# A change to a kernel

A Trainium2 kernel in Tile for eight cores. Each change is traced through the code before it is run; then its result is given, and at the end why.

## The inputs

From the reference program:

~~~python
kernel_name = 'mk_macaron_d1_jaxref_r8_b66e17'
~~~

The reference program's inputs, by name, type and shape, before any split over the cores:

~~~text
L0_attn_x: bfloat16 [4, 512, 128]
L0_attn_ln1_g: bfloat16 [128]
L0_attn_ln1_b: bfloat16 [128]
L0_attn_wq: bfloat16 [128, 128]
L0_attn_wk: bfloat16 [128, 128]
L0_attn_wv: bfloat16 [128, 128]
L0_attn_wo: bfloat16 [128, 128]
L0_attn_ln2_g: bfloat16 [128]
L0_attn_ln2_b: bfloat16 [128]
L0_attn_w1: bfloat16 [128, 512]
L0_attn_w2: bfloat16 [512, 128]
L0_ffn_router_W: bfloat16 [128, 8]
L0_ffn_router_b: bfloat16 [8]
L0_ffn_W1: bfloat16 [8, 128, 512]
L0_ffn_b1: bfloat16 [8, 512]
L0_ffn_W2: bfloat16 [8, 512, 128]
L0_ffn_b2: bfloat16 [8, 128]
~~~

## The kernel

This version passes the check below. Parts that the changes do not touch are left out, as marked.

~~~python
from concourse import mybir, bass
from concourse.libnrt import PhysicalAddress, logical_to_physical_core_id, get_dma_mask_from_physical
BF = mybir.dt.bfloat16
F32 = mybir.dt.float32
U32 = mybir.dt.uint32
I8 = mybir.dt.int8
ALU = mybir.AluOpType
ACT = mybir.ActivationFunctionType
AX = mybir.AxisListType
POOL = mybir.EngineType.Pool
D, E, FF, H, T = 128, 8, 512, 16, 128
EPS = 1e-5
EPS2 = EPS * EPS / (1.0 + EPS)
PIECES = [(0, 256), (256, 128), (384, 128)]
STT = ["f00", "f01", "a0", "a1", "b0", "b1", "f10", "f11"]
EPS6 = 9.98377799987793e-07
LN2 = 0.6931471805599453
PE = mybir.EngineType.PE
TURNED = (1,)
MODE = "AADADADD"
FOURS, LATE = [[0, 1, 2, 3], [4, 5, 6, 7]], [[0, 1, 2, 3], [4, 5], [6], [7]]
GROUPS = {"00": FOURS, "01": LATE, "10": FOURS, "11": LATE}
DSET = [e for e in range(8) if MODE[e] == "D"]
def input_shard_spec():
    return {"L0_attn_x": ("core_a", ("core_b", "hbm"), None)}
def _phys(arm, rank):
    lg = arm.logical - arm.logical % 8 + rank
    return logical_to_physical_core_id(lg, arm.node_id_4, trn_type="TRN2")
def _transfer(src, dst, core, mask, sem):
    pa = PhysicalAddress.from_phys(core)
    return bass.RemoteDMATransfer(
        dma_engine_mask=mask, srcs=[src],
        dsts=[bass.Dst(dst, rid=pa.rid, pnc=pa.pnc, write_sem=sem.sem)])
def send_group(cc, arm, src, dst, ranks, sem, per):
    ps = _phys(arm, arm.logical % 8)
    taken, out = 0, []
    for r in ranks:
        pd = _phys(arm, r)
        free = get_dma_mask_from_physical(ps, pd) & ~taken
        mine = [e for e in range(16) if free >> e & 1][:per]
        assert len(mine) == per
        m = sum(1 << e for e in mine)
        taken |= m
        out.append(_transfer(src, dst, pd, m, sem))
    cc.remote_dma_fused(out)
def send_home(cc, arm, src, own, at, sem):
    r = arm.logical % 8
    ps, pd = _phys(arm, r), _phys(arm, 0)
    if r == 0:
        cc.remote_dma_fused([_transfer(src[k], at(0, k), ps, m, sem) for k, m in enumerate((0x00FF, 0xFF00))])
        return
    legal = [e for e in range(16) if get_dma_mask_from_physical(ps, pd) >> e & 1]
    home = [sum(1 << legal[(4 * r + 2 * k + i) % len(legal)] for i in (0, 1)) for k in range(2)]
    cc.remote_dma_fused([_transfer(src[k], at(r, k), pd, home[k], sem) for k in range(2)] +
                        [_transfer(src[0], own(0), ps, 0xFFFF & ~sum(home), sem)])
    for i in range(1, 3):
        cc.remote_dma_fused([_transfer(src[0], own(i), ps, 0xFFFF, sem)])
PE_NS = 0.52
def pe(n, cols):
    return n * max(cols * PE_NS, 26)
def dve(n, src="p", acc=1.0):
    return ((62 if src == "p" else 66) + n / acc) / 0.96
def act(n, src="p", ptr=0):
    return ((61 if src == "p" else 112) + n) / 1.2 + 93 * ptr
LAT = {("D", "D"): 127, ("D", "P"): 175, ("D", "G"): 155, ("D", "A"): 150,
# ... lines 66 to 69 left out
    def __init__(self, alts, deps, alloc, uses, bonus):
        self.alts, self.deps, self.alloc, self.uses, self.bonus = alts, deps, alloc, uses, bonus
        self.outs, self.extra, self.after, self.shared = [], 0, 0, False
        self.eng = self.fn = self.start = self.end = None
class Sched:
    CAP = {"z": 5, "s": 5, "y": 4, "m": 2, "a": 4}
    LONG, LONG_CAP = "yma", 7
    def __init__(self, n):
        self.free = [(0.0, b) for b in range(n)]
        self.held = dict.fromkeys(self.CAP, 0)
        self.ops, self.made, self.bonus, self.names = [], {}, 0, {}
        self.bank_of, self.users, self.cls, self.last = {}, {}, {}, {}
    def at(self, token, ns):
        self.made[token] = ns
    def alias(self, token, *others):
        all_ = []
        for t in (token, *others):
            m = self.made.get(t, [])
            all_ += m if isinstance(m, list) else [m]
        self.made[token] = all_
    def op(self, alts, rd=(), wr=(), alloc=None, cls=None, uses=(), extra=0):
        deps = []
        for t in rd:
            m = self.made[t]
            deps += m if isinstance(m, list) else [m]
        o = Op(alts, [d for d in deps if isinstance(d, Op)], alloc, list(uses), self.bonus)
        o.after = max([d for d in deps if not isinstance(d, Op)], default=0)
        o.extra = extra
        for d in o.deps:
            d.outs.append(o)
        for t in wr:
            self.made[t] = o
        if alloc:
            self.cls[alloc] = cls
            o.uses.append(alloc)
        for u in o.uses:
            self.users.setdefault(u, []).append(o)
        n = self.names[wr[0]] = self.names.get(wr[0], 0) + 1
        o.name = wr[0] + "'" * (n - 1)
        self.ops.append(o)
        return o
    def ranks(self):
        for o in reversed(self.ops):
            own = min(a[1] for a in o.alts) + o.extra
            o.path = own + max([d.path + 160 for d in o.outs], default=0)
            o.bonus = max([o.bonus] + [d.bonus for d in o.outs if not d.shared])
            o.base = -(o.path + o.bonus)
    def run(self, order="", hold=False):
# ... lines 118 to 130 left out
        def ready(o, e):
            r = o.after
            for d in o.deps:
                if d.end is None:
                    return None
                r = max(r, d.end + d.extra + LAT[d.eng, e])
# ... lines 137 to 140 left out
            if o.alloc:
                c = self.cls[o.alloc]
                if not self.free or self.held[c] >= self.CAP[c] or (
                        c in self.LONG and sum(self.held[k] for k in self.LONG) >= self.LONG_CAP):
                    return None
                r = max(r, min(self.free)[0])
                if len(self.free) == 1 and any(w.rank < o.rank and all(d.end is not None for d in w.deps)
                                               for w in wants):
                    return None
            return r
        while left:
            nxt = []
            for e in "PDAG":
                if clock[e] > t + 1e-6:
                    nxt.append(clock[e])
                    continue
                best, soon = None, []
                for o in left:
                    mine = [a for a in o.alts if a[0] == e]
                    if not mine:
                        continue
                    r = ready(o, e)
                    if r is None:
                        continue
                    if r > t + 1e-6:
                        nxt.append(r)
                        if len(o.alts) == 1:
                            soon.append((r, o.rank))
                        continue
                    if len(o.alts) > 1 and any(
                            a[0] != e and max(clock[a[0]], ready(o, a[0])) + a[1] < t + mine[0][1] - 1 for a in o.alts):
                        nxt.append(t + 20)
                        continue
                    if best is None or o.rank < best[0].rank:
                        best = (o, mine[0])
                if best and not (hold and any(w < best[0].rank and r < t + 0.6 * best[1][1] for r, w in soon)):
                    o, a = best
                    o.eng, o.fn, o.start, o.end = e, a[2], t, t + a[1]
                    clock[e] = o.end
                    left.remove(o)
                    nxt.append(o.end)
                    if o.alloc:
                        b = min(self.free)
# ... lines 184 to 187 left out
                    for u in o.uses:
                        self.last[u] = (e, o.end)
                        if all(x.end is not None for x in self.users[u]):
                            self.held[self.cls[u]] -= 1
                            self.free.append((max(x.end for x in self.users[u]) + 150, self.bank_of[u]))
            later = [n for n in nxt if n > t + 1e-6]
            if left:
# ... lines 195 to 198 left out
    def keep_warm(self, fn, first, gap=330, ns=270):
        held = []
        for name, b in self.bank_of.items():
            us = self.users[name]
            held.append((b, min(u.start for u in us) - 50, max(u.end for u in us) + 150))
        pes = [o for o in self.ops if o.eng == "P"]
        new, t = [], first
        for o in pes + [None]:
            if o is None:
                break
            while t > 0 and o.start - t >= gap:
                ok = [b for b in range(8) if not any(h[0] == b and h[1] < t + ns and h[2] > t for h in held)]
                if ok:
                    d = Op([], [], None, [], 0)
                    d.eng, d.start, d.end, d.fn = "P", t, t + ns, (lambda b=ok[-1]: fn(b))
                    new.append(d)
                t += ns
            t = max(t, o.end)
        self.ops = sorted(self.ops + new, key=lambda o: o.start)
        return self.ops
def kernel(tc, ins, outs):
    nc = tc.nc
    x, out = ins["L0_attn_x"], outs[0]
    I = {k[3:]: v for k, v in ins.items()}
    V, A, G, P = nc.vector, nc.scalar, nc.gpsimd, nc.tensor
# ... lines 224 to 226 left out
    ):
        banks = [pp.tile([128, 512], F32, name=f"bank{i}") for i in range(8)]
        S = Sched(8)
        def sb(name, shape, dt=F32):
            return cp.tile(shape, dt, name=name)
        def bank(name, dt=F32):
            b = banks[S.bank_of[name]][:]
            return b if dt == F32 else b.bitcast(dt)
# ... lines 235 to 239 left out
        rb = sb("rb", [T, E], BF)
        b2n = sb("b2n", [128, D], BF)
        V.memset(b1n[:].bitcast(F32), 0.0)
        V.memset(b2n[:].bitcast(F32), 0.0)
        wqkv = sb("wqkv", [D, 3, D], BF)
        lnp = sb("lnp", [4, D], BF)
# ... lines 246 to 261 left out
        for k in range(0, E, 2):
            nc.sync.dma_start(out=w1[:, k:k + 2, :], in_=w1d[:, k:k + 2, :])
            if k == 0:
                A.dma_start(out=rb[:], in_=I["ffn_router_b"][None, :].broadcast_to([T, E]))
                A.dma_start(out=b2n[:E], in_=I["ffn_b2"][:, :])
            nc.sync.dma_start(out=w2[:, k:k + 2], in_=w2d[:, k:k + 2])
        for i, n in enumerate(("wk", "wv", "wq")):
# ... lines 269 to 279 left out
        for k in range(4):
            S.at(f"w1{k}", 3500 + 1600 * k)
            S.at(f"w2{k}", 4300 + 1600 * k)
        for n, ns in (("b1n", 3600), ("rw", 2600), ("rb", 4300), ("b2n", 5100), ("wqkv", 9700), ("lnp", 10300),
                      ("wo", 11200), ("aw1", 11800), ("aw2", 12200), ("w1r", 16500), ("rwp", 18000), ("rw0", 18000)):
            S.at(n, ns)
# ... lines 286 to 317 left out
        x0 = [sb(f"x0{t}", [T, 1]) for t in range(2)]
        pick = [sb(f"pick{t}", [T, D]) for t in range(2)]
        x3 = [sb(f"x3{t}", [T, D]) for t in range(2)]
        ve = [sb(f"ve{t}", [T, D + H], BF) for t in range(2)]
        with tc.manual_schedule():
# ... lines 323 to 340 left out
            for _ in range(7):
                P.matmul(banks[7][:], lhsT=junk[:, 0:128], rhs=junk[:], start=True, stop=True)
        seen = {}
        def passes(key, total, ap, pairs):
            for l, r in pairs:
                n = seen[key] = seen.get(key, 0) + 1
                P.matmul(ap, lhsT=l, rhs=r, start=n == 1, stop=n == total)
        def pe_op(n, cols, fn, **k):
            return S.op([("P", pe(n, cols), fn)], **k)
        def ve_op(ns, fn, **k):
            return S.op([("D", ns, fn)], **k)
        def copy_op(o, name, n, dt=F32, p=128, scale=None, **k):
            src = lambda: bank(name, dt)[:p, :n]
            return S.op([("D", dve(n, acc=2 if dt == BF else 1), lambda: V.tensor_copy(out=o, in_=src())),
                         ("A", act(n), lambda: A.copy(o, src()))], uses=[name], **k)
        def stats(key, src, tok, uses=()):
            st, mv = stt[:, STT.index(key), :], sb("mv" + key, [T, 2])
            ve_op(202, lambda: V.bn_stats(out=st[:, :6], in_=src()), rd=[tok] + (["mvf00"] if key == "f01" else []), wr=["st" + key], uses=uses)
            ve_op(75, lambda: V.bn_aggr(out=mv[:], in_=st), rd=["st" + key], wr=["mv" + key])
            return mv
        def rstd(key, mv, mvtok, more=None):
            r = sb("rs" + key, [T, 1])
            c = mv[:, 1:2]
            if more:
                c = sb("rc" + key, [T, 1])[:]
                ve_op(69, lambda: V.tensor_scalar(out=c, in0=mv[:, 1:2], scalar1=more, scalar2=None, op0=ALU.add),
                      rd=[mvtok], wr=["rc" + key])
            S.op([("G", 505, lambda: G.tensor_tensor(out=r[:], in0=c, in1=nhalf[:], op=ALU.pow))],
                 rd=["rc" + key if more else mvtok], wr=["rs" + key])
            return r
        def norm(key, src, tok, mv, mvtok, r, rtok, dt, pool=False, uses=(), o=None):
            c = 1 if o else 0
            o = o or sb("nrm" + key, [T, D], dt)
            f = lambda eng: lambda: eng.tensor_scalar(out=o[:, c:], in0=src()[:, c:], scalar1=mv[:, 0:1], scalar2=r[:],
                                                      op0=ALU.subtract, op1=ALU.mult)
            alts = [("D", 318 if dt == F32 or c else 223, f(V))] + ([("G", 763, f(G))] if pool else [])
            S.op(alts, rd=[tok, mvtok, rtok], wr=["nrm" + key], uses=uses)
            return o
        def transposed(key, src, tok):
            pe_op(1, 128, lambda: P.transpose(out=bank("T" + key, BF)[:, :128], in_=src[:], identity=ident[:]),
                  rd=[tok], wr=["T" + key], alloc="T" + key, cls="s")
        def gains(i, later):
            S.op([("D", 163, lambda: V.tensor_scalar(out=gc[i][:], in0=cen[:], scalar1=lnT[:, 2 * i:2 * i + 1],
                                                     scalar2=10.0 if i else (1.0 + EPS) ** -0.5,
                                                     op0=ALU.mult, op1=ALU.mult))], rd=["cen", "lnT0"] + later, wr=[f"gc{i}"])
            S.op([("G", 250, lambda: G.tensor_copy(out=bb[i][:], in_=lnT[:, 2 * i + 1:2 * i + 2].broadcast_to([128, 128])))],
                 rd=["lnT0"] + later, wr=[f"bb{i}"])
        def mlp_weights():
            gains(1, ["kvs0"])
            pe_op(1, 512, lambda: P.matmul(bank("aw1g")[:], lhsT=gc[1][:], rhs=aw1[:], start=True, stop=True),
                  rd=["gc1", "aw1"], wr=["aw1gP"], alloc="aw1g", cls="s")
            copy_op(aw1g[:], "aw1g", 512, rd=["aw1gP"], wr=["aw1g"])
            pe_op(1, 512, lambda: P.matmul(bank("bu")[:], lhsT=bb[1][:], rhs=aw1[:], start=True, stop=True),
                  rd=["bb1", "aw1"], wr=["buP"], alloc="bu", cls="s")
            S.op([("D", dve(512), lambda: V.tensor_scalar(out=bu10[:], in0=bank("bu"), scalar1=10.0, scalar2=None, op0=ALU.mult)),
                  ("A", act(512), lambda: A.activation(bu10[:], bank("bu"), ACT.Copy, scale=10.0))],
                 rd=["buP"], wr=["bu10"], uses=["bu"])
        def consts():
            S.bonus = 0
            def b1_t():
                for c in range(4):
                    P.transpose(out=bank("b1t", BF)[:, c * E:(c + 1) * E], in_=b1n[:E, c::4], identity=ident[:E, :E])
            pe_op(4, 32, b1_t, rd=["b1n"], wr=["b1tp"], alloc="b1t", cls="s")
            ve_op(98, lambda: V.tensor_copy(out=b1t[:].rearrange("p e c -> p c e"),
                                            in_=bank("b1t", BF)[:, :32].rearrange("p (c e) -> p c e", e=E)),
                  rd=["b1tp"], wr=["b1t"], uses=["b1t"])
            ve_op(85, lambda: V.tensor_scalar(out=nb1[:], in0=b1t[:], scalar1=-1.0, scalar2=None, op0=ALU.mult),
                  rd=["b1t"], wr=["nb1"])
            def late_ones():
                for tile_, v in ((oneb[:], 1.0), (one[:, 0, :], 1.0 / 128), (one[:, 1, :], 0.0), (one[:, 2, :], 1.0 / 128),
                                 (eps_row[:], 0.0),
                                 (eps_row[0:1], EPS6), (eps_row[32:33], 1e-6 - EPS6)):
                    G.memset(tile_, v)
            S.op([("G", 900, late_ones)], rd=["rsf01"], wr=["ones"])
            S.op([("G", 80, lambda: G.iota(iota8[:], pattern=[[1, E]], base=0, channel_multiplier=0))],
                 rd=["rsf01"], wr=["iota"])
            def head_mask():
                G.memset(hm[:], 1.0)
                G.affine_select(out=hm[:], in_=hm[:], compare_op=ALU.is_ge, fill=0.0,
                                base=0, pattern=[[-8, H]], channel_multiplier=1)
                G.affine_select(out=hm[:], in_=hm[:], compare_op=ALU.is_ge, fill=0.0,
                                base=7, pattern=[[8, H]], channel_multiplier=-1)
                for t in range(2):
                    G.memset(ve[t][:, D:], 1.0)
            S.op([("G", 750, head_mask)], rd=["rsf01"], wr=["hm"])
            S.op([("G", 260, lambda: G.tensor_copy(out=mask[:, 0:D].rearrange("p (h e) -> p h e", e=8),
                                                   in_=hm[:].unsqueeze(2).broadcast_to([128, H, 8])))], rd=["hm"], wr=["m0"])
            S.op([("G", 110, lambda: G.tensor_copy(out=mask[:, D:], in_=hm[:]))], rd=["m0"], wr=["mask"])
            pe_op(1, 128, lambda: P.transpose(out=bank("lnp", BF)[:, :4], in_=lnp[:], identity=ident[:4, :4]),
                  rd=["lnp"], wr=["lnpT"], alloc="lnp", cls="s")
            ve_op(69, lambda: V.tensor_copy(out=lnT[:], in_=bank("lnp", BF)[:, :4]), rd=["lnpT"], wr=["lnT0"], uses=["lnp"])
            S.op([("G", 250, lambda: G.tensor_copy(out=ident32[:], in_=ident[:]))], rd=["rsf01"], wr=["ident32"])
            S.op([("D", 102, lambda: V.tensor_scalar(out=cen[:], in0=ident[:], scalar1=-1.0 / D, scalar2=None,
                                                     op0=ALU.add))], rd=["nb1"], wr=["cen"])
            gains(0, [])
            flat = lambda t: t[:].rearrange("p a b -> p (a b)")
            def b_kvq():
                P.matmul(bank("bkvq")[:, :384], lhsT=oneb[:], rhs=flat(one), start=True, stop=False)
                P.matmul(bank("bkvq")[:, :384], lhsT=bb[0][:], rhs=flat(wqkv), start=False, stop=True)
            pe_op(1, 384, lambda: P.matmul(bank("wkvq")[:, :384], lhsT=gc[0][:], rhs=flat(wqkv), start=True, stop=True),
                  rd=["gc0", "wqkv"], wr=["wkvqP"], alloc="wkvq", cls="s")
            copy_op(flat(wkvq), "wkvq", 384, rd=["wkvqP"], wr=["wkvq"])
            pe_op(2, 384, b_kvq, rd=["bb0", "wqkv", "ones"], wr=["bkvqP"], alloc="bkvq", cls="s")
            copy_op(flat(bkvq), "bkvq", 384, rd=["bkvqP"], wr=["bkvq"])
        def ffn2_weights():
            for e in range(E):
                for f in range(2):
                    at = slice(f * 256, f * 256 + 256)
                    sub = lambda eng, e=e, at=at: eng.tensor_tensor(out=w1p[:, e, at], in0=w1[:, e, at], in1=w1r[:, e, at], op=ALU.subtract)
                    S.op([("D", 202, lambda sub=sub: sub(V)), ("G", 623, lambda sub=sub: sub(G))], rd=["w1r", f"w1{e // 2}"],
                         wr=[f"w1s{e}{f}"])
            for k in range(0, E, 2):
                S.op([("G", 10, lambda k=k: nc.sync.dma_start(out=w1p[0:1, k:k + 2], in_=I["ffn_b1"][k:k + 2].unsqueeze(0)))],
                     rd=[f"w1s{e}{f}" for e in range(k, k + 2) for f in range(2)], wr=[f"w1p{k}"], extra=2300)
        def ffn_in(t, src, tok, w, uses=()):
            q = f"{w}{t}"
            mv = stats("f" + q, src, tok, uses)
            r = rstd("f" + q, mv, "mvf" + q)
            xn = norm("f" + q, src, tok, mv, "mvf" + q, r, "rsf" + q, BF, uses=uses,
                      o=xn1[t] if w else None)
            if w:
                S.op([("D", 190, lambda: V.tensor_scalar(out=x0[t][:], in0=x3[t][:, 0:1], scalar1=mv[:, 0:1], scalar2=r[:],
                                                        op0=ALU.subtract, op1=ALU.mult)),
                      ("G", 339, lambda: G.tensor_scalar(out=x0[t][:], in0=x3[t][:, 0:1], scalar1=mv[:, 0:1], scalar2=r[:],
                                                         op0=ALU.subtract, op1=ALU.mult))],
                     rd=[f"x3s_{t}", "mvf" + q, "rsf" + q], wr=["x0" + q])
            if w:
                transposed("f" + q, xn, "nrmf" + q)
            else:
                pe_op(1, 128, lambda: P.matmul(bank("Tf" + q)[:, :128], lhsT=xn[:], rhs=perm[:], start=True, stop=True),
                      rd=["nrmf" + q], wr=["Tf" + q], alloc="Tf" + q, cls="s")
            xT = sb("xT" + q, [D, T], BF)
            copy_op(xT[:], "Tf" + q, 128, BF if w else F32, rd=["Tf" + q], wr=["xT" + q])
            return xT, xn
        def ffn(t, src, tok, w, otile, otok, xT, xn):
            q = f"{w}{t}"
            turned = w == 0 and t in TURNED
            lg, mx = sb("lg" + q, [T, E]), sb("mx" + q, [T, 8])
            ix, oh, ohf = sb("ix" + q, [T, 8], U32), ohs[q], sb("ohf" + q, [T, E])
            ex, sm, pr, nm = sb("ex" + q, [T, E]), sb("sm" + q, [T, 1]), sb("pr" + q, [T, 1]), sb("nm" + q, [T, 1])
            gT = sb("gT" + q, [128, T], BF)
            pe_op(1, 8, lambda: P.matmul(bank("lp" + q)[:, :E], lhsT=xT[:], rhs=(rwp if w else rw)[:], start=True, stop=True),
                  rd=["xT" + q, "rwp" if w else "rw"], wr=["lp" + q], alloc="lp" + q, cls="s")
            if w:
                ve_op(138, lambda: V.scalar_tensor_tensor(out=lg[:], in0=rw0[:], scalar=x0[t][:], in1=bank("lp" + q)[:, :E],
                                                         op0=ALU.mult, op1=ALU.add),
                      rd=["lp" + q, "rw0", "x0" + q], wr=["lg" + q], uses=["lp" + q])
            else:
                ve_op(77, lambda: V.tensor_tensor(out=lg[:], in0=bank("lp" + q)[:, :E], in1=rb[:], op=ALU.add),
                      rd=["lp" + q, "rb"], wr=["lg" + q], uses=["lp" + q])
            ve_op(77, lambda: V.max(out=mx[:], in_=lg[:]), rd=["lg" + q], wr=["mx" + q])
            ve_op(77, lambda: V.max_index(out=ix[:], in_max=mx[:], in_values=lg[:]), rd=["mx" + q, "lg" + q], wr=["ix" + q])
            if w:
                ohi = sb("ohi" + q, [T, E], U32)
                ve_op(77, lambda: V.tensor_tensor(out=ohi[:], in0=iota8[:], in1=ix[:, 0:1].broadcast_to([T, E]), op=ALU.is_equal),
                      rd=["ix" + q, "iota"], wr=["ohi" + q])
            else:
                ve_op(77, lambda: V.tensor_tensor(out=ohf[:], in0=iota8[:], in1=ix[:, 0:1].broadcast_to([T, E]), op=ALU.is_equal),
                      rd=["ix" + q, "iota"], wr=["ohf" + q])
            if w == 0:
                S.op([("G", 151, lambda: G.tensor_scalar(out=nm[:], in0=mx[:, 0:1], scalar1=-1.0, scalar2=LN2,
                                                         op0=ALU.mult, op1=ALU.add))], rd=["mx" + q], wr=["nm" + q])
                S.op([("A", 286, lambda: A.activation(ex[:], lg[:], ACT.Exp, bias=nm[:], accum_out=sm[:]))],
                     rd=["nm" + q, "lg" + q], wr=["sm" + q])
            else:
                dl = sb("dl" + q, [T, E])
                S.op([("G", 281, lambda: G.tensor_scalar(out=dl[:], in0=lg[:], scalar1=mx[:, 0:1], scalar2=LN2,
                                                         op0=ALU.subtract, op1=ALU.add))], rd=["mx" + q, "lg" + q], wr=["dl" + q])
                for i in (0, 4):
                    S.op([("G", 980, lambda i=i: G.tensor_tensor(out=ex[:, i:i + 4], in0=ee[:, i:i + 4],
                                                                 in1=dl[:, i:i + 4], op=ALU.pow))],
                         rd=["dl" + q] + (["ex" + q] if i else []), wr=["ex" + q])
                ve_op(75, lambda: V.reduce_sum(out=sm[:], in_=ex[:], axis=AX.X), rd=["ex" + q], wr=["sm" + q])
            ve_op(75, lambda: V.reciprocal(out=pr[:], in_=sm[:]), rd=["sm" + q], wr=["pr" + q])
            g, gtok, gb = (ohi, "ohi" + q, oh) if w else (ohf, "ohf" + q, oh)
            if w == 0:
                g, gb, gtok = sb("g" + q, [T, E]), gbs[t], "g" + q
                ve_op(133, lambda: V.tensor_scalar(out=g[:], in0=ohf[:], scalar1=pr[:], scalar2=None, op0=ALU.mult),
                      rd=["ohf" + q, "pr" + q], wr=["g" + q])
            S.op([("G", 150, lambda: G.tensor_copy(out=gb[:, :E], in_=g[:]))], rd=[gtok], wr=["gb" + q])
            pe_op(1, 128, lambda: P.transpose(out=bank("gp" + q, BF)[:, :T], in_=gb[:], identity=ident[:]),
                  rd=["gb" + q], wr=["gp" + q], alloc="gp" + q, cls="s")
            copy_op(gT[:], "gp" + q, T, BF, rd=["gp" + q], wr=["gT" + q])
            starts = []
            for group in GROUPS[q]:
                ytok = []
                Y = f"y{q}{group[0]}"
                for k, e in enumerate(group):
                    Z = f"z{q}{e}"
                    h = sb(f"h{q}{e}", [128, 4, T], BF)
                    def l1(Z=Z, e=e):
                        for c in range(4):
                            P.matmul(bank(Z)[:, c * T:(c + 1) * T], lhsT=(w1p if w else w1)[:, e, c::4], rhs=xT[:], start=True, stop=True)
                    pe_op(4, 128, l1, rd=["xT" + q] + ([f"w1s{e}0", f"w1s{e}1", f"w1p{e // 2 * 2}"] if w else [f"w1{e // 2}"]), wr=[Z], alloc=Z, cls="z")
                    parts = [f"h{Z}0"]
                    if w:
                        S.op([("D", dve(4 * T), lambda Z=Z, h=h: V.tensor_scalar(
                                  out=h[:].rearrange("p c t -> p (c t)"), in0=bank(Z), scalar1=0.0, scalar2=None, op0=ALU.max)),
                              ("A", act(4 * T), lambda Z=Z, h=h: A.activation(
                                  h[:].rearrange("p c t -> p (c t)"), bank(Z), ACT.Relu))],
                             rd=[Z], wr=[f"h{Z}0"], uses=[Z])
                    elif MODE[e] == "D":
                        ve_op(dve(4 * T), lambda Z=Z, h=h, e=e: V.tensor_tensor(
                            out=h[:], in0=bank(Z).rearrange("p (c t) -> p c t", t=T),
                            in1=nb1[:, e, :].unsqueeze(2).broadcast_to([128, 4, T]), op=ALU.max),
                            rd=[Z, "nb1"], wr=[f"h{Z}0"], uses=[Z])
                    else:
                        for c0 in (0, 2):
                            def relu(Z=Z, h=h, c0=c0, e=e):
                                for c in (c0, c0 + 1):
                                    A.activation(h[:, c, :], bank(Z)[:, c * T:(c + 1) * T], ACT.Relu, bias=b1t[:, e, c:c + 1])
                            S.op([("A", 2 * act(T, "p", 1), relu)], rd=[Z, "b1t"], wr=[f"h{Z}{c0}"], uses=[Z])
                        parts.append(f"h{Z}2")
                    ytok.append(f"Y{Z}")
                    def l2(h=h, e=e, k=k, Y=Y):
                        for c in range(4):
                            P.matmul(bank(Y)[:, k * D:(k + 1) * D], lhsT=h[:, c, :], rhs=w2[:, e, c, :],
                                     start=c == 0, stop=c == 3)
                    pe_op(4, 128, l2, rd=parts + [f"w2{e // 2}"] + ([ytok[0]] if k else []), wr=[f"Y{Z}"],
                          **(dict(alloc=Y, cls="y") if k == 0 else dict(uses=[Y])))
                if w:
                    for k, e in enumerate(group):
                        ve_op(198, lambda k=k, e=e, Y=Y: V.copy_predicated(
                            out=pick[t][:], mask=ohi[:, e:e + 1].broadcast_to([T, D]), data=bank(Y)[:, k * D:(k + 1) * D]),
                            rd=ytok + ["ohi" + q], wr=[f"pick{q}{e}"], uses=[Y])
                    continue
                for k in range(0, len(group), 2):
                    es = group[k:k + 2]
                    e0, n = es[0], len(es)
                    starts.append(e0)
                    yg = sb(f"yg{q}{e0}", [T, n, D], BF)
                    def gate_v(yg=yg, Y=Y, k=k, e0=e0, n=n):
                        V.tensor_tensor(out=yg[:], in0=bank(Y)[:, k * D:(k + n) * D].rearrange("p (k d) -> p k d", d=D),
                                        in1=g[:, e0:e0 + n].unsqueeze(2).broadcast_to([T, n, D]), op=ALU.mult)
                    def gate_a(yg=yg, Y=Y, k=k, e0=e0, n=n):
                        for i in range(n):
                            A.activation(yg[:, i, :], bank(Y)[:, (k + i) * D:(k + i + 1) * D], ACT.Copy, scale=g[:, e0 + i:e0 + i + 1])
                    S.op([("D", dve(n * D), gate_v), ("A", n * act(D, "p", 1), gate_a)], rd=ytok + [gtok],
                         wr=[f"yg{q}{e0}"], uses=[Y])
                    later = e0 != GROUPS[q][0][0]
                    pe_op(n, 128, lambda yg=yg, n=n: passes("acc" + q, 10, bank("acc" + q)[:, :D], [
                        (ident[:], yg[:, i, :]) for i in range(n)]), rd=[f"yg{q}{e0}"] + ([f"acc{q}0"] if later else []),
                        wr=[f"acc{q}{e0}"],
                        **(dict(uses=["acc" + q]) if later else dict(alloc="acc" + q, cls="a")))
                    if turned:
                        pe_op(n, 128, lambda yg=yg, n=n: passes("act" + q, 10, bank("act" + q)[:, :T], [
                            (yg[:, i, :], ident[:]) for i in range(n)]),
                            rd=[f"yg{q}{e0}"] + ([f"act{q}0"] if later else []), wr=[f"act{q}{e0}"],
                            **(dict(uses=["act" + q]) if later else dict(alloc="act" + q, cls="a")))
            if q == "00":
                for e in DSET:
                    def b1w2(e=e):
                        for c in range(4):
                            P.matmul(bank("bp")[:, e:e + 1], lhsT=w2[:, e, c, :], rhs=nb1[:, e, c:c + 1], start=c == 0, stop=c == 3)
                    pe_op(4, 1, b1w2, rd=["nb1", f"w2{e // 2}"] + (["bp%d" % DSET[0]] if e != DSET[0] else []), wr=[f"bp{e}"],
                          **(dict(alloc="bp", cls="s") if e == DSET[0] else dict(uses=["bp"])))
                e0 = DSET[0]
                while e0 in DSET:
                    e1 = next(e for e in range(e0, 9) if e not in DSET)
                    ve_op(73, lambda e0=e0, e1=e1: V.tensor_scalar(out=b2c[:, e0:e1], in0=bank("bp")[:, e0:e1], scalar1=-1.0,
                                                                   scalar2=None, op0=ALU.mult),
                          rd=[f"bp{e}" for e in DSET], wr=[f"b2c{e0}"], uses=["bp"])
                    e0 = next((e for e in DSET if e > e1), None)
                def b2_all():
                    P.matmul(bank("b2e")[:, :D], lhsT=ident[:], rhs=b2n[:], start=True, stop=False)
                    P.matmul(bank("b2e")[:, :D], lhsT=b2c[:], rhs=ident[:], start=False, stop=True)
                pe_op(2, 128, b2_all, rd=["b2n"] + [k for k in S.made if k.startswith("b2c")], wr=["b2eP"], alloc="b2e", cls="s")
                copy_op(b2e[:], "b2e", D, rd=["b2eP"], wr=["b2e"])
            if w:
                x3b = sb(f"x3b{t}", [T, D])
                pe_op(1, 128, lambda: P.matmul(bank("b2" + q)[:, :D], lhsT=gT[:], rhs=b2n[:], start=True, stop=True),
                      rd=["gT" + q, "b2n"], wr=["b2" + q], alloc="b2" + q, cls="s")
                ve_op(263, lambda: V.scalar_tensor_tensor(out=x3b[:], in0=bank("b2" + q)[:, :D], scalar=pr[:], in1=src,
                                                          op0=ALU.mult, op1=ALU.add), rd=["b2" + q, "pr" + q, tok], wr=["x3b" + q], uses=["b2" + q])
                ve_op(263, lambda: V.scalar_tensor_tensor(out=otile[:], in0=pick[t][:], scalar=pr[:], in1=x3b[:],
                                                          op0=ALU.mult, op1=ALU.add),
                      rd=["x3b" + q] + [f"pick{q}{e}" for e in range(E)], wr=[otok])
                return
            pe_op(1, 128, lambda: passes("acc" + q, 10, bank("acc" + q)[:, :D], [(gT[:], b2e[:])]),
                  rd=["gT" + q, "b2e", f"acc{q}0"], wr=[f"accb{q}"], uses=["acc" + q])
            if turned:
                pe_op(2, 128, lambda: passes("act" + q, 10, bank("act" + q)[:, :T], [(b2e[:], gT[:]), (xb[:, t, :], perm[:])]),
                      rd=["gT" + q, "b2e", f"act{q}0"], wr=[f"actb{q}"], uses=["act" + q])
                S.alias(f"actb{q}", *[f"act{q}{e}" for e in starts])
            pe_op(1, 128, lambda: passes("acc" + q, 10, bank("acc" + q)[:, :D], [(perm[:], xb[:, t, :])]),
                  rd=[f"acc{q}0"], wr=[otok], uses=["acc" + q])
            S.alias(otok, *[f"acc{q}{e}" for e in starts], f"accb{q}")
        def attention(t):
            q, X = f"{t}", f"acc0{t}"
            tok = f"x1_{t}"
            src = lambda: bank(X)[:, :D]
            x1T, x1 = sb("x1T" + q, [D, T], BF), sb("x1" + q, [T, D])
            mv = stats("a" + q, src, tok, [X])
            copy_op(x1[:], X, D, rd=[tok, "st" + "a" + q], wr=["x1s" + q])
            if t in TURNED:
                copy_op(x1T[:], f"act0{t}", T, rd=[f"actb0{t}"], wr=["x1T" + q])
            else:
                x1h = sb("x1h" + q, [T, D], BF)
                copy_op(x1h[:], X, D, rd=[tok], wr=["x1h" + q])
                transposed("a" + q, x1h, "x1h" + q)
                copy_op(x1T[:], "Ta" + q, 128, BF, rd=["Ta" + q], wr=["x1T" + q])
            r2 = rstd("a" + q, mv, "mva" + q)
            pe_op(1, 128, lambda: P.matmul(bank("k" + q)[:, :D], lhsT=x1T[:], rhs=wkvq[:, 0, :], start=True, stop=True),
                  rd=["x1T" + q, "wkvq"], wr=["kP" + q], alloc="k" + q, cls="z")
            pe_op(1, 256, lambda: P.matmul(bank("vq" + q)[:, :2 * D], lhsT=x1T[:],
                                           rhs=wkvq[:, 1:3, :].rearrange("p a b -> p (a b)"), start=True, stop=True),
                  rd=["x1T" + q, "wkvq"], wr=["vqP" + q], alloc="vq" + q, cls="z")
            def scaled(nm, o, src_bank, at, i):
                ve_op(263, lambda: V.scalar_tensor_tensor(out=o, in0=bank(src_bank)[:, at:at + D], scalar=r2[:],
                                                          in1=bkvq[:, i, :], op0=ALU.mult, op1=ALU.add),
                      rd=["kP" + q if i == 0 else "vqP" + q, "rsa" + q, "bkvq"], wr=[nm + q], uses=[src_bank])
            def phi(nm, k1):
                ex, o = sb(f"e{nm}{q}", [T, D]), sb(f"p{nm}{q}", [T, D], BF)
                S.op([("A", act(128, "s", 1), lambda: A.activation(ex[:], k1[:], ACT.Exp, bias=neg1[:]))],
                     rd=[nm + q], wr=[f"e{nm}{q}"])
                ve_op(202, lambda: V.scalar_tensor_tensor(out=o[:], in0=ex[:], scalar=1.0, in1=k1[:],
                                                          op0=ALU.min, op1=ALU.max),
                      rd=[f"e{nm}{q}", nm + q], wr=[f"p{nm}{q}"])
                return o
# ... lines 660 to 663 left out
            pk = phi("k", k1)
            pe_op(1, 144, lambda: P.matmul(bank("kvp" + q)[:, :D + H], lhsT=pk[:], rhs=ve[t][:], start=True, stop=True),
                  rd=["pk" + q, "ve" + q], wr=["kvp" + q], alloc="kvp" + q, cls="s")
            ve_op(219, lambda: V.tensor_tensor(out=kvs[t][:], in0=bank("kvp" + q)[:, :D + H], in1=mask[:], op=ALU.mult),
                  rd=["kvp" + q, "mask"], wr=["kvs" + q], uses=["kvp" + q])
            S.op([("G", 300, lambda: exchange(t))], rd=["kvs" + q], wr=["kvr" + q], extra=1700)
# ... lines 670 to 672 left out
            r1 = rstd("h" + q, mv, "mva" + q, EPS - EPS2)
            hf = norm("h" + q, lambda: x1[:], "x1s" + q, mv, "mva" + q, r1, "rsh" + q, F32, pool=True)
            x1hf = sb("x1hf" + q, [T, D])
            S.op([("G", 409, lambda: G.tensor_tensor(out=x1hf[:], in0=x1[:], in1=hf[:], op=ALU.add))],
                 rd=["x1s" + q, "nrmh" + q], wr=["x1hf" + q])
            if t == 1:
                S.op([("A", 1450, lambda: A.activation(tiny[:], tiny[:], ACT.Gelu_apprx_tanh))],
                     rd=["eq0", "eq1", "ek0", "ek1", "sm00", "sm01"], wr=["gelu"]).shared = True
            return hf, x1hf, pq
        def attention_out(t, hf, x1hf, pq, x3):
            q = f"{t}"
            pe_op(1, 50, lambda: P.matmul(bank("den" + q)[:, :H], lhsT=oneb[:], rhs=eps_row[:], start=True, stop=False),
                  rd=["pqT" + q, "ones"], wr=["nde" + q], alloc="den" + q, cls="a")
            def mm_den():
                for s in range(4):
                    P.matmul(bank("den" + q)[:, :H], lhsT=pq[:], rhs=kvr[t][:, s, D:], start=False, stop=s == 3)
            def mm_num():
                for s in range(4):
                    P.matmul(bank("num" + q)[:, :D], lhsT=pq[:], rhs=kvr[t][:, s, :D], start=s == 0, stop=s == 3)
            pe_op(4, 50, mm_den, rd=["kvr" + q, "pqT" + q, "nde" + q], wr=["den" + q], uses=["den" + q])
            pe_op(4, 128, mm_num, rd=["den" + q], wr=["num" + q], alloc="num" + q, cls="s")
            rd, at = sb("rd" + q, [T, H]), sb("at" + q, [T, D], BF)
            ve_op(165, lambda: V.reciprocal(out=rd[:], in_=bank("den" + q)[:, :H]), rd=["den" + q], wr=["rd" + q],
                  uses=["den" + q])
            ve_op(202, lambda: V.tensor_tensor(out=at[:].rearrange("p (h e) -> p h e", e=8),
                                               in0=bank("num" + q)[:, :D].rearrange("p (h e) -> p h e", e=8),
                                               in1=rd[:].unsqueeze(2).broadcast_to([T, H, 8]), op=ALU.mult),
                  rd=["rd" + q, "num" + q], wr=["at" + q], uses=["num" + q])
            transposed("o" + q, at, "at" + q)
# ... lines 702 to 707 left out
            M = "mo" + q
# ... lines 709 to 722 left out
            for h, (f0, n) in enumerate(PIECES):
                U, W = f"u{q}{h}", slice(f0, f0 + n)
                pe_op(1, n, lambda U=U, W=W, n=n: P.matmul(bank(U)[:, :n], lhsT=x2T[:], rhs=aw1g[:, W], start=True, stop=True),
                      rd=["x2T" + q, "aw1g"], wr=[U], alloc=U, cls="z")
                ve_op(65 + dve(n), lambda U=U, W=W, n=n: V.scalar_tensor_tensor(
                          out=qi[:, W], in0=bank(U)[:, :n], scalar=r[:], in1=bu10[:, W], op0=ALU.mult, op1=ALU.add),
                      rd=[U, "rsb" + q, "bu10"], wr=["qi" + U], uses=[U])
                S.op([("A", act(n, "s"), lambda W=W: A.activation(ga[:, W], qi[:, W], ACT.Gelu_apprx_tanh, scale=0.1))],
                     rd=["qi" + U, "gelu"], wr=["ga" + U])
                def t_ga(U=U, W=W, n=n):
                    for c in range(n // 128):
                        P.transpose(out=bank("G" + U, BF)[:, c * 128:(c + 1) * 128],
                                    in_=ga[:, W][:, c * 128:(c + 1) * 128], identity=ident[:])
                pe_op(n // 128, 128, t_ga, rd=["ga" + U], wr=["GT" + U], alloc="G" + U, cls="z")
                copy_op(gaT[:, f0 // 128:(f0 + n) // 128, :].rearrange("p c t -> p (c t)"), "G" + U, n, BF, rd=["GT" + U], wr=["gaT" + U])
                pe_op(n // 128, 128, lambda f0=f0, n=n: passes(M, 6, bank(M)[:, :D], [
                    (gaT[:, c, :], aw2[:, c, :]) for c in range(f0 // 128, (f0 + n) // 128)]), rd=["gaT" + U, "aw2", "mob" + q],
                    wr=["mo" + U], uses=[M])
            S.alias(f"x3_{t}", *[f"mou{q}{h}" for h in range(len(PIECES))])
            copy_op(x3[:], M, D, rd=[f"x3_{t}"], wr=[f"x3s_{t}"])
        with tc.collective(replica_groups=[list(range(8))],
                           shared_outs=[a[:] for a in (*kvr, *og)], sems=4) as cc:
            sems = cc.sems
            def exchange(t):
                for arm in tc.SwitchCoreId([POOL]):
                    r = arm.logical % 8
                    g = r // 4 * 4
                    send_group(cc, arm, kvs[t][:], kvr[t][:, r - g, :], range(g, g + 4), sems[t], 4)
                cc.wait_inc(sems[t], 16, acquire=[kvr[t][:]])
            def gather(t):
                def at(r, k):
                    return og[t][r % 2 * 64:r % 2 * 64 + 64, r // 2, k, :]
                for arm in tc.SwitchCoreId([POOL]):
                    send_home(cc, arm, [yo[t][64 * k:64 * k + 64, :] for k in range(2)], lambda i: at(i, 0), at, sems[2 + t])
                cc.wait_inc(sems[2 + t], 44, acquire=[og[t][:]])
                ov = out.rearrange("(g t) (j p s) d -> p g t j (s d)", g=2, t=2, j=2, s=2)
                for g, e in enumerate((nc.sync, A if t else nc.sync)):
                    e.dma_start(out=ov[:, g, t], in_=og[t][:, 2 * g:2 * g + 2].rearrange("p j s d -> p j (s d)"))
            got, xT = [], []
            for t in range(2):
                S.bonus = 40000 * (1 - t)
                xT.append(ffn_in(t, lambda t=t: xb[:, t, :], "x", 0))
            S.bonus = 0
            consts()
            for t in range(2):
                S.bonus = 40000 * (1 - t)
                ffn(t, None, "x", 0, None, f"x1_{t}", *xT[t])
                got.append(attention(t))
            S.bonus = 40000
            mlp_weights()
# ... lines 773 to 782 left out
            S.run()
            order = S.keep_warm(lambda b: P.matmul(banks[b][:], lhsT=junk[:, 0:128], rhs=junk[:], start=True, stop=True), 5000)
            with tc.manual_schedule():
                for o in order:
                    o.fn()
~~~

## The check

Each version is built for the chip and then run in the instruction-level simulator with its race detector on. The run must end, and the outputs must be finite and agree with the reference within bounds. A version can fail by a data race, a semaphore race, a deadlock, NaN or inf, wrong values, a read of memory that it has not written, or a refusal by the build. The simulator fills memory that was never written with NaN and refuses most reads of bytes that still belong to an earlier tile. Tile gives a tile its slot at its first write; tiles of one tag take their slots in the order in which the code first writes them, while other ready work may be reordered; a deadlock over slots is found when the kernel is built.

## Change 1, to the kernel above

~~~diff
--- before.py
+++ after.py
@@ -522,6 +522,17 @@
                   rd=["gb" + q], wr=["gp" + q], alloc="gp" + q, cls="s")
             copy_op(gT[:], "gp" + q, T, BF, rd=["gp" + q], wr=["gT" + q])
             starts = []
+            if w:
+                x3b = sb(f"x3b{t}", [T, D])
+                pe_op(1, 128, lambda: P.matmul(bank("b2" + q)[:, :D], lhsT=gT[:], rhs=b2n[:], start=True, stop=True),
+                      rd=["gT" + q, "b2n"], wr=["b2" + q], alloc="b2" + q, cls="s")
+                ve_op(263, lambda: V.scalar_tensor_tensor(out=x3b[:], in0=bank("b2" + q)[:, :D], scalar=pr[:], in1=src,
+                                                          op0=ALU.mult, op1=ALU.add), rd=["b2" + q, "pr" + q, tok], wr=["x3b" + q], uses=["b2" + q])
+                lone = [g_[0] for g_ in GROUPS[q] if len(g_) == 1]
+                if lone:
+                    gl = sb("gl" + q, [T, E])
+                    ve_op(73, lambda: V.tensor_scalar(out=gl[:], in0=ohi[:], scalar1=pr[:], scalar2=None, op0=ALU.mult),
+                          rd=["ohi" + q, "pr" + q], wr=["gl" + q])
             for group in GROUPS[q]:
                 ytok = []
                 Y = f"y{q}{group[0]}"
@@ -558,11 +569,26 @@
                                      start=c == 0, stop=c == 3)
                     pe_op(4, 128, l2, rd=parts + [f"w2{e // 2}"] + ([ytok[0]] if k else []), wr=[f"Y{Z}"],
                           **(dict(alloc=Y, cls="y") if k == 0 else dict(uses=[Y])))
+                if w and len(group) == 1:
+                    e = group[0]
+                    to, totok = (otile, otok) if group is GROUPS[q][-1] else (sb(f"x3c{q}{e}", [T, D]), f"x3c{q}{e}")
+                    fr, frtok = sums[-1]
+                    ve_op(263, lambda to=to, fr=fr, e=e, Y=Y: V.scalar_tensor_tensor(out=to[:], in0=bank(Y)[:, :D], scalar=gl[:, e:e + 1], in1=fr[:],
+                                                              op0=ALU.mult, op1=ALU.add), rd=ytok + [frtok, "gl" + q], wr=[totok], uses=[Y])
+                    sums.append((to, totok))
+                    continue
                 if w:
                     for k, e in enumerate(group):
-                        ve_op(198, lambda k=k, e=e, Y=Y: V.copy_predicated(
+                        ve_op(202, lambda k=k, e=e, Y=Y: V.copy_predicated(
                             out=pick[t][:], mask=ohi[:, e:e + 1].broadcast_to([T, D]), data=bank(Y)[:, k * D:(k + 1) * D]),
-                            rd=ytok + ["ohi" + q], wr=[f"pick{q}{e}"], uses=[Y])
+                            rd=ytok + ["ohi" + q] + ([f"pick{q}{e - 1}"] if e else []), wr=[f"pick{q}{e}"], uses=[Y])
+                    if not lone or GROUPS[q].index(group) + 1 == GROUPS[q].index([lone[0]]):
+                        if lone or group is GROUPS[q][-1]:
+                            to, totok = (sb(f"x3c{q}", [T, D]), f"x3c{q}") if lone else (otile, otok)
+                            ve_op(263, lambda to=to: V.scalar_tensor_tensor(out=to[:], in0=pick[t][:], scalar=pr[:], in1=x3b[:],
+                                                                          op0=ALU.mult, op1=ALU.add),
+                                  rd=["x3b" + q, f"pick{q}{e}"], wr=[totok])
+                            sums = [(to, totok)]
                     continue
                 for k in range(0, len(group), 2):
                     es = group[k:k + 2]
@@ -607,14 +633,6 @@
                 pe_op(2, 128, b2_all, rd=["b2n"] + [k for k in S.made if k.startswith("b2c")], wr=["b2eP"], alloc="b2e", cls="s")
                 copy_op(b2e[:], "b2e", D, rd=["b2eP"], wr=["b2e"])
             if w:
-                x3b = sb(f"x3b{t}", [T, D])
-                pe_op(1, 128, lambda: P.matmul(bank("b2" + q)[:, :D], lhsT=gT[:], rhs=b2n[:], start=True, stop=True),
-                      rd=["gT" + q, "b2n"], wr=["b2" + q], alloc="b2" + q, cls="s")
-                ve_op(263, lambda: V.scalar_tensor_tensor(out=x3b[:], in0=bank("b2" + q)[:, :D], scalar=pr[:], in1=src,
-                                                          op0=ALU.mult, op1=ALU.add), rd=["b2" + q, "pr" + q, tok], wr=["x3b" + q], uses=["b2" + q])
-                ve_op(263, lambda: V.scalar_tensor_tensor(out=otile[:], in0=pick[t][:], scalar=pr[:], in1=x3b[:],
-                                                          op0=ALU.mult, op1=ALU.add),
-                      rd=["x3b" + q] + [f"pick{q}{e}" for e in range(E)], wr=[otok])
                 return
             pe_op(1, 128, lambda: passes("acc" + q, 10, bank("acc" + q)[:, :D], [(gT[:], b2e[:])]),
                   rd=["gT" + q, "b2e", f"acc{q}0"], wr=[f"accb{q}"], uses=["acc" + q])
~~~

### Trace

1. The hunks in order.
 - Hunk 1 (`if w:` after `gT`): moves `x3b{t}`, the matmul into bank `b2{q}` (class "s") and its add to before the expert loop. It adds `lone` and, where `lone` is not empty, an SBUF tile `gl{q}` [T, 8] fp32.
 - Hunk 2a: a one-expert group no longer goes through `pick`. A `scalar_tensor_tensor` reads bank `Y`, `gl[:, e:e+1]` and the previous sum, and writes `x3c{q}{e}` or `otile`.
 - Hunk 2b: the `copy_predicated` ops become a token chain through `pick{q}{e-1}`, with cost 202 instead of 198. After the last group that uses `pick`, `pick*pr + x3b` is written to `x3c{q}` or `otile`.
 - Hunk 3: removes the old `x3b` ops and the old final sum. No semaphore or remote transfer changes.

2. Moved block: is each operand made before it is read? The matmul reads token `gT{q}`, made by the `copy_op` just above it, and `b2n`. The add reads `pr{q}`, made by `V.reciprocal` earlier in the same call, and `tok`, a parameter that the old block also read. `op` looks up `self.made[t]` at creation, and every name is there by then. The bank is taken with `alloc="b2" + q` and has one other user, the add, which needs no further bank. It therefore cannot hold the bank in a cycle.

3. Control flow for t=0, q="10". `GROUPS["10"]` is FOURS, so `lone` is [] and no `gl` exists. Group [0,1,2,3]: the four picks are chained 0→1→2→3; `not lone` is true, but `lone or group is GROUPS[q][-1]` is false, so no sum is made. Group [4..7]: pick 4 reads `pick103`, which is made. After the loop `e` is 7, and the sum goes to `otile`/`otok`, reading `x3b10` and `pick107`. The chain covers all eight picks, so replacing the old list of eight tokens by the last one loses no order.

4. Control flow for t=1, q="11". LATE is [[0,1,2,3],[4,5],[6],[7]], so `lone` is [6,7] and `GROUPS[q].index([6])` is 2.
 - Group 0: 0+1=1, not 2; picks only.
 - Group [4,5]: 1+1=2, so `x3c11` = pick·pr + x3b, reading `pick115`, and `sums` becomes [(x3c11, "x3c11")].
 - Group [6]: `fr` is `x3c11`, and the output is the new tile `x3c116`.
 - Group [7]: `group is GROUPS[q][-1]` holds because the loop iterates that same list. `fr` is `x3c116` and the output is `otile`/`otok`.
 `sums` is assigned before its first `sums[-1]`. The lambdas bind `to`, `fr`, `e` and `Y` as defaults; `gl`, `x3b` and `pr` are never rebound in the call.

5. Arithmetic. `ohi` holds 0 or 1 in uint32, so `gl` = ohi·pr is pr at the chosen expert and 0 elsewhere. A row choosing expert 2 gets pick·pr + x3b + 0·Y6 + 0·Y7, the old value. A row choosing 6 must get x3b + pr·Y6. That requires pick·pr to be 0 in that row, so `pick[1]` must hold zero where none of experts 0 to 5 was chosen.

6. Is that so? Previously the eight masks covered every row, so the final content of `pick` did not depend on its start. Now rows of experts 6 and 7 keep their initial bytes. If those were never written, the op that writes `x3c11` would read unwritten bytes of `pick[1]`. `pick = [sb(f"pick{t}", [T, D]) for t in range(2)]` stands at kernel scope, immediately before a `manual_schedule` block whose first lines (323 to 340) are left out. The printed lines neither show nor exclude a zeroing of `pick` there.

7. What the printed code says indirectly: `pick` is used only inside `ffn`, where private tiles such as `lg` and `dl` are created locally. The companions `x0` and `x3` are shared between functions, and `ve` is set up outside its user. Placement at kernel scope would serve an initial write in the startup block. Also, the first predicated copy leaves most rows at the start value, which would leave NaN on the way in the passing kernel if nothing filled them. This is an inference and keeps the question open.

8. Legality of the new vector ops. The lone-group op has one PSUM tensor, `bank(Y)[:, :D]`, with `fr` and the pointer scalar `gl[:, e:e + 1]` in SBUF. The Trainium skill's PSUM page allows a VectorE instruction at most one tensor input from PSUM and does not count pointer scalars. `gl` reads uint32 with an fp32 scalar; VectorE computes in fp32 and 0 or 1 is exact. `x3c11` = pick, pr, x3b is all SBUF. All start at partition 0, so the different-quadrant hang does not arise.

9. Banks and order. Does delaying the lone groups' release make a bank cycle? `y116` is now held until `x3c11`, hence until `y110` and `y114` have been picked. CAP "y" is 4. A cycle would need, for instance, `y104`, `y114`, `y116` and `y117` all held while `y100` and `y110` wait. `ranks` gives `base = -(path + bonus)`, and the chain makes the path of group 0 longest, then [4,5], [6], [7], so early groups are preferred. Weights also arrive in expert order by `w1p0`, `w1p2`, and so on. Parts of `ready` and `run` are left out, so exact times cannot be formed, but nothing printed drives the inverted order. A pick reads its Y through `uses=[Y]` and `rd=ytok`, so a bank is not freed before its last reader.

10. Same-engine neighbours: picks, `x3c11`, `x3c116` and `otile` are all VectorE ops, each naming its predecessor's token in `rd`. The Trainium skill warns that a VectorE read after write needs a semaphore even on one engine. Tile generates it from the tile accesses, and the traced order is writer before reader.

11. Names and space: `gl11`, `x3c11` and `x3c116` are new and distinct; `x3b0` and `x3b1` are still created once each. Growth is two 512-byte tiles and one small tile per partition; the total cannot be formed.

12. Weighing: control flow, operands, banks and order close. The riskiest new access is the read of `pick[1]` by `x3c11` in rows of experts 6 and 7. No printed line closes it. The kernel-scope tile beside the hidden startup block makes a zero fill likelier than not. Without it, the first failure would be NaN. The forecast is a pass with that reservation.

Verdict before the run: it passes the check (chance of passing: 68 in 100).

### Result

The version read memory that it had not written, or went out of bounds.

~~~text
concourse.bass_interp.WorkerFailure: Worker process crashed during simulation: 1 (exit code 1), 2 (exit code 1), 3 (exit code 1), 4 (exit code 1), 5 (exit code 1), 6 (exit code 1), 7 (exit code 1), 8 (exit code 1)
Worker 1 raised RuntimeError: Attempt to read data for sbuf tensor pick1_203 (id: 70) accessed memory that's partially uninitialized
(The other workers' errors are in this exception's `raised`, and on stderr.)
~~~

## Trying a fix

Step 6 names the fault: "pick1_203" is `pick[1]`, read whole by `x3c11` while its rows of experts 6 and 7 have no writer. It needs one zero fill before the schedule; `pick[0]` stays covered by eight masks.

~~~diff
--- before.py
+++ after.py
@@ -318,4 +318,5 @@
         x0 = [sb(f"x0{t}", [T, 1]) for t in range(2)]
         pick = [sb(f"pick{t}", [T, D]) for t in range(2)]
+        V.memset(pick[1][:], 0.0)
         x3 = [sb(f"x3{t}", [T, D]) for t in range(2)]
         ve = [sb(f"ve{t}", [T, D + H], BF) for t in range(2)]
~~~

The fill is traced before every predicated copy, so Tile orders it first, and rows choosing expert 6 or 7 give 0·pr + x3b into `x3c11`. It adds no tile, bank or token and leaves the scheduled order unchanged. What remains is a second fault hidden by the first: the uint32 read that makes `gl11`. It looks sound in the printed lines. Chance of passing: 90 in 100.

The patched version passed the check.

The run confirms that the fill of `pick[1]` ends the refusal and that the version then passes; it was not run on a chip. The patch cures the fault and keeps the change whole, for one more VectorE instruction ahead of the schedule. It fixes the index by hand: were `GROUPS["10"]` also given one-expert groups, `pick[0]` would need the same fill.

## Why change 1 failed

The rule that decides comes from the check: bytes must be written before they are read. Before the change, the final sum waited for `[f"pick{q}{e}" for e in range(E)]`, and the one-hot masks of those eight copies together covered every row. On a chip (not run), by the code, whatever lay in the uncovered rows would be multiplied by `pr` and added to the output.

The trace in hindsight. Step 6 found the exact rows and the exact read, then left the question open. Step 7 tipped it the wrong way: it took as a sign of a fill that the first predicated copy "would leave NaN on the way in the passing kernel if nothing filled them". That NaN does no harm unless it is read, and nothing reads `pick` between the copies in the printed code. The passing kernel needed no fill and so proves none, as step 6 had itself said. Nor is the placement of `pick` at kernel scope evidence of a write.

Step 12 therefore weighed an unsupported fill as "likelier than not". It also named NaN as the first failure; the check lists a read of unwritten memory separately, and that is what stopped the run. The bank worry of step 9 did not appear in the patched version's run, which keeps the one-expert groups.

To carry over. When a change removes some writers from a set of predicated copies that together covered a tile, check which rows are still written before the full read. An earlier pass with complete coverage is no sign that the tile was initialised.
